# A change to a kernel

A Trainium2 kernel in raw Bass. Each change is traced through the code before it is run; then its result is given, and at the end why.

## The inputs

From the reference program:

~~~python
kernel_name = 'mk_gnn_preln_d4_gnn_r32_c1ab6c'
~~~

The reference program's inputs, by name, type and shape:

~~~text
x: float32 [3125, 128]
src: int32 [103125]
dst: int32 [103125]
edge_type_8: int32 [103125]
L0_gnn_W_root: float32 [128, 128]
L0_gnn_W_rel: float32 [128, 128]
L0_gnn_b_rel: float32 [128]
L0_gnn_gamma: float32 [128]
L0_gnn_beta: float32 [128]
L1_gnn_W_self0: float32 [128, 128]
L1_gnn_W_neigh0: float32 [128, 128]
L1_gnn_b0: float32 [128]
L1_gnn_W_self1: float32 [128, 128]
L1_gnn_W_neigh1: float32 [128, 128]
L1_gnn_b1: float32 [128]
L2_gnn_W_src: float32 [128, 128]
L2_gnn_b_src: float32 [128]
L2_gnn_W_dst: float32 [128, 128]
L2_gnn_b_dst: float32 [128]
L2_gnn_att: float32 [8, 16]
L2_gnn_bias_out: float32 [128]
L2_gnn_ln_gamma: float32 [128]
L2_gnn_ln_beta: float32 [128]
L3_gnn_w1: float32 [8, 128, 128]
L3_gnn_sl1: float32 [128, 128]
L3_gnn_b1: float32 [128]
L3_gnn_w2: float32 [8, 128, 128]
L3_gnn_sl2: float32 [128, 128]
L3_gnn_b2: float32 [128]
~~~

## The kernel

This version passes the check below. Parts that the changes do not touch are left out, as marked.

~~~python
from contextlib import ExitStack
import concourse.bass as bass
# ... lines 3 to 8 stand in the diff
ENG = mybir.EngineType
P = 128
N = 3125
E = 103125
NT = -(-N // P)
NP = NT * P
LAST = N - (NT - 1) * P
ET = -(-E // P)
U = 13
IT = ET // U
BATCHES = ((0, 3), (3, 7), (7, 10), (10, U))
SPAN = ((0, 7), (7, U))
W = 4096 + P
R = 8
HEADS = 8
# ... lines 24 to 26 left out
EPS = 1e-5
BIG = 1e30
LEAD = 4
# ... lines 30 to 35 stand in the diff
        self.eng, self.sem, self.n = eng, sem, 0
    def after(self, *marks):
        if self.n:
            self.eng.wait_ge(self.sem, self.n)
        for sem, n in marks:
            self.eng.wait_ge(sem, n)
        return self.eng
    def need(self, *marks):
        for sem, n in marks:
            self.eng.wait_ge(sem, n)
        return self.eng
    def did(self, ins):
        ins.then_inc(self.sem, 1)
        self.n += 1
        return (self.sem, self.n)
    def now(self):
        return (self.sem, self.n)
class Dma:
    def __init__(self, sem):
        self.sem, self.n = sem, 0
    def did(self, ins):
        ins.then_inc(self.sem, 16)
        self.n += 16
        return (self.sem, self.n)
    def now(self):
        return (self.sem, self.n)
def build(nc, a, out):
    with ExitStack() as ctx:
        def sem(name):
            return ctx.enter_context(nc.semaphore(name))
        def sb(name, shape, dt=F32):
            return ctx.enter_context(nc.sbuf_tensor(name, shape, dt))
        V = Lane(nc.vector, sem("s_dve"))
        A = Lane(nc.scalar, sem("s_act"))
        T = Lane(nc.tensor, sem("s_pe"))
        G = Lane(nc.gpsimd, sem("s_pool"))
        hot_n, mm_n, add_n = sem("s_onehot"), sem("s_product"), sem("s_added")
        tr_n, trc_n, rl_n, lk_n = sem("s_hotT"), sem("s_hotT_copied"), sem("s_relu"), sem("s_leaky")
        lg_n, lgc_n = sem("s_logits"), sem("s_logits_copied")
        s_row = [sem(f"s_row{k}") for k in range(U)]
        s_odd = [sem(f"s_oddrow{k}") for k in range(U)]
        s_win = [sem(f"s_win{k}") for k in range(U)]
        s_save = [sem(f"s_save{g}") for g in range(len(BATCHES))]
        s_lgout = sem("s_logits_out")
        s_lp = [sem("s_probA"), sem("s_probB")]
        s_xe = [sem("s_rowsA"), sem("s_rowsB")]
        msg_n, pb_n = sem("s_msg"), sem("s_pbc")
        hots_n, summed_n = sem("s_round_hots"), sem("s_tile_summed")
        cnt = {}
# ... lines 85 to 90 left out
        X = sb("X", [P, NT, P])
        H = sb("H", [P, NT, P])
        HT = sb("HT", [P, NP])
# ... lines 94 to 106 stand in the diff
        d0 = sb("d0", [P, ET + U + 1], I32)
        d0row = sb("d0row", [1, IT + 1, 16], I32)
        offrow = sb("offrow", [1, IT + 1, 16], I32)
        iota_i = sb("iota_i", [P, P], I32)
# ... lines 111 to 117 stand in the diff
        bcol = {n: sb("c_" + n, [P, 1]) for n in ("L0_b_rel", "L0_gamma", "L0_beta", "L2_att",
                                                    "L3_b1", "L3_b2")}
        bfull = {n: sb("f_" + n, [P, P]) for n in ("L1_b0", "L1_b1", "L2_bias_out",
                                                   "L2_ln_gamma", "L2_ln_beta")}
        w_sd = sb("w_sd", [P, 2 * P])
        b_sd = sb("b_sd", [P, 2 * P])
        attm = sb("attm", [P, HEADS])
# ... lines 125 to 147 stand in the diff
        lg_e = dram("lg_e", [ET * P, HEADS])
        pr_e = dram("pr_e", [ET * P, HEADS])
        s_in = Dma(sem("s_in"))
# ... lines 151 to 177 stand in the diff
                       (w_sd[:, 0:P], "L2_gnn_W_src"), (w_sd[:, P:2 * P], "L2_gnn_W_dst"),
                       (Wt["L3_sl1"], "L3_gnn_sl1"), (Wt["L3_sl2"], "L3_gnn_sl2")):
            s_par.did(nc.sync.dma_start(dst[:, :], a[k]))
# ... lines 181 to 184 left out
        s_par.did(nc.sync.dma_start(bcol["L2_att"][:, :], a["L2_gnn_att"].rearrange("h (c a) -> (h c) a", a=1)))
        for dst, k in ((bfull["L1_b0"], "L1_gnn_b0"), (bfull["L1_b1"], "L1_gnn_b1"),
                       (b_sd[:, 0:P], "L2_gnn_b_src"), (b_sd[:, P:2 * P], "L2_gnn_b_dst"),
# ... lines 188 to 227 stand in the diff
            for g in range(0, NT, per_bank):
                b = 4 + rot[0] % 4
                rot[0] += 1
# ... lines 231 to 253 left out
        def to(dst, view, func=ACT.Copy):
# ... lines 255 to 262 left out
        def plus_row(dst, row, then=None):
# ... lines 264 to 280 left out
            V.did(V.after().tensor_scalar(st["mean"][:, :], st["sum"][:, :], 1.0 / P, None, ALU.mult))
            m = V.did(V.after().tensor_tensor(dst[:, :, :], src[:, :, :], bc(st["mean"][:, :]), ALU.subtract))
# ... lines 283 to 286 left out
            return V.did(V.after(m).reciprocal(st["rstd"][:, :], st["sd"][:, :]))
        def pre_norm():
            normalise(X, H)
# ... lines 290 to 298 stand in the diff
            return nc.vector.tensor_scalar(hot[:, k, :], iota[:, :], rel[:, bass.ds(col, 1)], None, ALU.is_equal)
# ... lines 300 to 309 stand in the diff
        def add_window(k, i, first, base, mmbase, n):
            nc.vector.wait_ge(mm_n, mmbase + i * U + (k + 1))
            nc.vector.wait_ge(add_n, base + i * U + k)
            av = acc[:, 0:n, bass.ds(first, P)]
            pv = pb[k % 4][:, 0:n * P].rearrange("p (a w) -> p a w", a=n)
# ... lines 315 to 359 stand in the diff
            return (s_row if t % (2 * U) < U else s_odd)[t % U]
        def round_hots(i):
# ... lines 362 to 368 stand in the diff
            return zeros_into_banks(start=True, stop=False)
        def sum_in_banks(table, index, ready):
            hots0, summed0 = cnt[hots_n], cnt[summed_n]
            got0 = {s: cnt[s] for s in (*s_row, *s_odd)}
            def gather_rows_of_tiles():
                nc.gpsimd.wait_ge(*tabled)
                nc.gpsimd.wait_ge(*ready)
                nc.gpsimd.wait_ge(mm_n, cnt[mm_n])
                for t in range(ET):
                    nc.gpsimd.wait_ge(summed_n, summed0 + max(0, t - 2 * U + 1))
                    nc.gpsimd.indirect_dma_start(
                        slot(t), None, table[:, :],
                        bass.IndirectOffsetOnAxis(ap=index[:, t:t + 1], axis=0)).then_inc(slot_sem(t), 16)
            def compare_rounds():
                nc.vector.wait_ge(mm_n, cnt[mm_n])
                nc.vector.wait_ge(summed_n, summed0)
# ... lines 385 to 393 stand in the diff
                    skip_runtime_bounds_check_because="clamped on the chip")[1]
            def add_tiles():
                nc.tensor.wait_ge(*placed)
                place = places(0)
                for i in range(IT):
                    nc.tensor.wait_ge(hots_n, hots0 + i + 1)
                    for k in range(U):
                        t = i * U + k
                        nc.tensor.wait_ge(slot_sem(t), got0[slot_sem(t)] + 16 * (t // (2 * U) + 1))
                        nc.tensor.matmul(sums[:, bass.ds(place[k], P)], slot(t), round_hots(i)[:, k, :],
                                         start=False, stop=False).then_inc(summed_n, 1)
                    if i < IT - 1:
                        place = places(i + 1)
            gather_rows_of_tiles()
            compare_rounds()
            add_tiles()
            closed = zeros_into_banks(start=False, stop=True)
            cnt[hots_n] += IT
            cnt[summed_n] += ET
# ... lines 413 to 429 stand in the diff
                lo = j * STRIDE
                n = STRIDE if j < BANKS - 1 else 512
                nc.tensor.matmul(pb[j][:, 0:n], Wt[w][:, :], HT[:, lo:lo + n], start=False, stop=False)
        def relu_of_banks(dst, bias, done):
            b = bcol[bias][:, 0:1]
            head = dst[:, STRIDE:BANKS * STRIDE].rearrange("p (j c) -> p j c", c=STRIDE)[:, :, 0:P]
            A.did(A.after(done).activation(head, bank[:, 0:BANKS - 1, STRIDE:512], ACT.Identity, bias=b))
            A.did(nc.scalar.activation(dst[:, 0:P], pb[0][:, 0:P], ACT.Relu, bias=b))
            mid = dst[:, 0:(BANKS - 1) * STRIDE].rearrange("p (j c) -> p j c", c=STRIDE)[:, :, P:STRIDE]
            A.did(nc.scalar.activation(mid, bank[:, 0:BANKS - 1, P:STRIDE], ACT.Relu, bias=b))
# ... lines 440 to 452 stand in the diff
            s = slice(c * CH, (c + 1) * CH)
            nc.tensor.matmul(pb[b][:, 0:CH], Wt["L0_rel"][:, :], AT[:, s], start=True, stop=False)
# ... lines 455 to 460 left out
        V.did(V.after().tensor_scalar(bn["mean"][:, :], bn["sum"][:, :], 1.0 / N, None, ALU.mult))
        m = V.did(V.after().tensor_scalar(B1T[:, :], B1T[:, :], bn["mean"][:, 0:1], None, ALU.subtract))
# ... lines 463 to 467 left out
        m = V.did(V.after().tensor_tensor(bn["scale"][:, :], bn["rstd"][:, :], bcol["L0_gamma"][:, :], ALU.mult))
        m = A.did(A.after(m).activation(HT[:, :], B1T[:, :], ACT.Relu, bias=bcol["L0_beta"][:, 0:1],
                                        scale=bn["scale"][:, 0:1]))
# ... lines 471 to 509 stand in the diff
        s_tab.did(nc.sync.dma_start(xs_t.rearrange("(t p) d -> p t d", p=P), both[:, :, 0:P]))
        t2 = s_tab.did(nc.sync.dma_start(xd_t[0:NP, :].rearrange("(t p) d -> p t d", p=P), both[:, :, P:2 * P]))
        for q, s in enumerate((*s_save, s_lgout)):
            lo, hi = q * P // (len(s_save) + 1), (q + 1) * P // (len(s_save) + 1)
            nc.sync.dma_start(xd_t[NP + lo:NP + hi, :], ones[lo:hi, :]).then_inc(s, 16)
            cnt[s] += 16
            nc.sync.wait_ge(s, cnt[s])
        tab = s_tab.now()
# ... lines 518 to 520 left out
        def load_window(k, tile):
            first = nc.sync.value_load(d0[0:1, bass.ds(tile, 1)], min_val=0, max_val=N)
# ... lines 523 to 530 stand in the diff
                load_window(k, k).then_inc(s_win[k], 16)
# ... lines 532 to 537 stand in the diff
        A.after()
        def turn_hot(k):
            nc.tensor.transpose(pb[TB[k]][:, 0:P], hot[:, k, :], ident[:, :]).then_inc(tr_n, 1)
        def copy_hot(k):
            nc.scalar.activation(hotT[:, k, :], pb[TB[k]][:, 0:P], ACT.Copy).then_inc(trc_n, 1)
        for k in (0, 1):
            nc.tensor.wait_ge(hot_n, base[hot_n] + k + 1)
# ... lines 545 to 547 left out
        for t in range(ET):
# ... lines 549 to 552 left out
            nc.gpsimd.indirect_dma_start(
                rows[:, k, :], None, xs_t[:, :],
                bass.IndirectOffsetOnAxis(ap=srcs[:, t:t + 1], axis=0)).then_inc(s_row[k], 16)
        for i in range(IT):
            n0 = i * U
            first = first_nodes(ENG.SP, n0 + U)
# ... lines 559 to 690 left out
        base = dict(cnt)
# ... lines 692 to 740 left out
        done = (add_n, cnt[add_n])
# ... lines 742 to 797 left out
        ready = relation_tables(A.now(), s_par.now())
# ... lines 799 to 802 left out
        done = sum_in_banks(rel_t, relidx, ready)
# ... lines 804 to 809 left out
        ready = relation_tables(m, w2)
        own_into_banks("L3_sl2")
        done = sum_in_banks(rel_t, relidx, ready)
# ... lines 813 to 817 left out
        nc.sync.wait_ge(*V.now())
        s_out = Dma(sem("s_out"))
        s_out.did(nc.sync.dma_start(out[0:(NT - 1) * P, :].rearrange("(t p) d -> p t d", p=P), X[:, 0:NT - 1, :]))
        s_out.did(nc.sync.dma_start(out[(NT - 1) * P:N, :], X[0:LAST, NT - 1, :]))
        nc.sync.wait_ge(*s_out.now())
def kernel(**inputs):
# ... lines 824 to 827 left out
    src, dst, typ = (np.ascontiguousarray(inputs[n]) for n in ("src", "dst", "edge_type_8"))
    src = np.concatenate([src, np.zeros(pad, src.dtype)])
# ... lines 830 to 838 stand in the diff
    for n, v in inputs.items():
        if n not in ("src", "dst", "edge_type_8"):
# ... lines 841 to 849 left out
~~~

## The check

Each version is built for the chip and then run in the instruction-level simulator with its race detector on. The run must end, and the outputs must be finite and agree with the reference within bounds. A version can fail by a data race, a semaphore race, a deadlock, NaN or inf, wrong values, a read of memory that it has not written, or a refusal by the build. The simulator fills memory that was never written with NaN and refuses most reads of bytes that still belong to an earlier tile.

## Change 1, to the kernel above

~~~diff
--- before.py
+++ after.py
@@ -3,6 +3,8 @@
 from concourse import mybir
 F32 = mybir.dt.float32
 I32 = mybir.dt.int32
+F16 = mybir.dt.float16
+B16 = mybir.dt.bfloat16
 ALU = mybir.AluOpType
 ACT = mybir.ActivationFunctionType
 AX = mybir.AxisListType
@@ -30,6 +32,24 @@
 STRIDE = 512 - P
 BANKS = 8
 LASTFIRST = NP - P
+HI = NT
+WD = 4
+CELLS = HI * WD
+KT = 7
+STEPS_OF = 19
+SLOTS = STEPS_OF + 1
+EPOCHS = 84
+STEPS = EPOCHS * STEPS_OF
+QUARTER = STEPS // 4
+GROUP = 4
+WINDOWS = EPOCHS // GROUP
+SPANNED = GROUP * STEPS_OF + 1
+CHUNK = 112
+CHUNKS = 7
+DST = CHUNK * WD
+BLOCKS = CHUNK * CHUNKS
+assert EPOCHS % GROUP == 0 and STEPS % 4 == 0 and STEPS >= ET + BLOCKS - 1 and KT * P >= BLOCKS
+assert BLOCKS * WD >= N and SLOTS % 4 == 0 and SLOTS // 4 * CELLS <= 512
 assert ET % U == 0 and ET * P >= E and CH * 4 <= 2048
 class Lane:
     def __init__(self, eng, sem):
@@ -94,13 +114,6 @@
         B1 = sb("B1", [P, NT, P])
         B1T = B1[:, :, :].rearrange("p t d -> p (t d)")
         invdeg = sb("invdeg", [P, NP])
-        acc = sb("acc", [P, 2, W])
-        buffers = sb("edge_buffers", [P, 4, U, P])
-        rows = buffers[:, 0]
-        hot = buffers[:, 1]
-        win = buffers[:, 2]
-        pbc = buffers[:, 3]
-        hotT = pbc
         srcs = sb("srcs", [P, ET + U], I32)
         relidx = sb("relidx", [P, ET + U], I32)
         rel = sb("rel", [P, ET + U])
@@ -111,7 +124,7 @@
         iota = sb("iota", [P, P])
         ident = sb("ident", [P, P])
         ones = sb("ones", [P, P])
-        zeros = sb("zeros", [P, 512], mybir.dt.bfloat16)
+        zeros = sb("zeros", [P, 512], F16)
         Wt = {n: sb("w_" + n, [P, P]) for n in ("L0_rel", "L0_root", "L1_s0", "L1_n0", "L1_s1", "L1_n1",
                                                 "L3_sl1", "L3_sl2")}
         wrel = sb("wrel", [P, R, P])
@@ -125,23 +138,12 @@
         st = {n: sb("st_" + n, [P, NT]) for n in ("sum", "mean", "var", "sd", "rstd")}
         st["sd8"] = sb("st_rden", [P, NT, HEADS])
         bn = {n: sb("bn_" + n, [P, 1]) for n in ("sum", "mean", "ss", "var", "sd", "rstd", "scale")}
-        rl = sb("rl", [P, 3, P])
-        lk = sb("lk", [P, 3, P])
-        lgs = sb("lgs", [P, U * HEADS])
-        prob = sb("prob", [P, U, HEADS])
-        lg = sb("lg", [P, ET, HEADS])
-        fst = sb("fst", [P, ET])
-        lst = sb("lst", [P, ET])
-        dstr = {n: sb("dstr_" + n, [P, ET], I32) for n in ("own", "prev", "next")}
-        car = sb("car", [P, 2 * HEADS])
-        cs = sb("cs", [HEADS, 4, P])
         sums = ctx.enter_context(nc.psum_tensor("sums", [P, BANKS * 512], F32))
         pb = [sums[:, i * 512:(i + 1) * 512] for i in range(BANKS)]
         bank = sums[:, :].rearrange("p (j c) -> p j c", c=512)
-        stage = [b[:, 0:R, :] for b in (rows, hot, win, pbc)]
         def dram(name, shape):
             return nc.dram_tensor(name, shape, F32, kind="Internal").ap()
-        tabs = [dram(f"tab{i}", [NP, P]) for i in range(3)]
+        adj = dram("adj", [P, (KT * P + SPANNED) * CELLS])
         xs_t, xd_t = dram("xs_t", [NP, P]), dram("xd_t", [W, P])
         rel_t = dram("rel_t", [R * NP, P])
         xs_e = dram("xs_e", [IT, P, U, P])
@@ -151,27 +153,55 @@
         s_x = Dma(sem("s_x"))
         s_par = Dma(sem("s_par"))
         mz = V.did(V.after().memset(X[:, NT - 1, :], 0.0))
-        mz2 = V.did(V.after().memset(srcs[:, ET:ET + U], 0))
+        V.did(V.after().memset(srcs[:, ET:ET + U], 0))
         V.did(V.after().memset(rel[:, ET:ET + U], 0.0))
         V.did(V.after().memset(relidx[:, ET:ET + U], 0))
         d0z = V.did(V.after().memset(d0[:, ET:ET + U + 1], 0))
         V.did(V.after().memset(zeros[:, :], 0.0))
         onz = V.did(V.after().memset(ones[:, :], 1.0))
+        dense = ExitStack()
+        def tmp(stack, name, shape, dt=F32):
+            return stack.enter_context(nc.sbuf_tensor(name, shape, dt))
+        los = tmp(dense, "edge_lo", [P, EPOCHS, STEPS_OF], F16)
+        cells = tmp(dense, "edge_cell", [P, EPOCHS, STEPS_OF], F16)
+        iota_lo = tmp(dense, "iota_lo", [P, P, STEPS_OF], F16)
+        iota_cell = tmp(dense, "iota_cell", [P, CELLS], F16)
+        steprow = tmp(dense, "steprow", [1, EPOCHS, 32], I32)
+        epochrow = tmp(dense, "epochrow", [1, WINDOWS, 16], I32)
+        windowrow = tmp(dense, "windowrow", [1, WINDOWS], I32)
+        early = ExitStack()
+        srow = tmp(early, "src_rows", [P, KT, P], I32)
+        drow = tmp(early, "dst_rows", [P, KT, P], I32)
+        dlast = tmp(early, "dst_last", [P, ET], I32)
+        hi_i = tmp(early, "hi_i", [P, 2, KT, P], I32)
+        digits = tmp(early, "digits", [P, 4, KT, P], B16)
+        below = tmp(early, "tiles_below", [P, KT * ET], B16)
+        past = tmp(early, "blocks_past", [P, KT, STEPS], B16)
+        at_tile = past
+        ones16 = tmp(early, "ones16", [P, P], B16)
+        iota_si = tmp(early, "iota_si", [P, STEPS], I32)
+        iota_s = tmp(early, "iota_s", [P, STEPS])
+        iota_ci = tmp(early, "iota_ci", [P, CELLS], I32)
+        pid_i = tmp(early, "pid_i", [P, KT], I32)
+        pid = tmp(early, "pid", [P, KT])
+        first_d = tmp(early, "block_first", [P, KT])
+        starts = tmp(early, "block_starts", [P, KT])
+        bs = tmp(early, "step_block", [P, STEPS])
+        ts = iota_s
+        rels = iota_si[:, :].bitcast(F32)
+        inside = below[:, 0:2 * STEPS].bitcast(F32)
+        b0 = tmp(early, "epoch_block", [1, EPOCHS])
+        nc.sync.wait_ge(*d0z)
+        s_tabin = Dma(sem("s_tabin"))
+        s_tabin.did(nc.sync.dma_start(dlast[:, :], a["dst_last"].to_broadcast([P, ET])))
+        s_tabin.did(nc.sync.dma_start(srow[:, :, :], a["src_rows"]))
+        s_tabin.did(nc.sync.dma_start(drow[:, :, :], a["dst_rows"]))
         nc.sync.wait_ge(*mz)
         s_x.did(nc.sync.dma_start(X[:, 0:NT - 1, :], a["x"][0:(NT - 1) * P, :].rearrange("(t p) d -> p t d", p=P)))
         s_x.did(nc.sync.dma_start(X[0:LAST, NT - 1, :], a["x"][(NT - 1) * P:N, :]))
-        typ = B1T[:, 0:ET].bitcast(I32)
-        dcol = B1T[:, ET:2 * ET].bitcast(I32)
-        nc.sync.wait_ge(*d0z)
-        s_in.did(nc.sync.dma_start(srcs[:, 0:ET], a["src_col"]))
-        s_in.did(nc.sync.dma_start(typ, a["type_col"]))
-        s_in.did(nc.sync.dma_start(dcol, a["dst_col"]))
-        s_in.did(nc.sync.dma_start(d0[:, 0:ET], a["dst_first"].to_broadcast([P, ET])))
-        for n in ("own", "prev", "next"):
-            s_par.did(nc.sync.dma_start(dstr[n][:, :], a["dst_" + n]))
         raw = {"L1_s0": a["L1_gnn_W_self0"], "L1_n0": a["L1_gnn_W_neigh0"],
                "L1_s1": a["L1_gnn_W_self1"], "L1_n1": a["L1_gnn_W_neigh1"]}
-        wraw = {n: win[:, j, :] for j, n in enumerate(raw)}
+        wraw = {n: invdeg[:, j * P:(j + 1) * P] for j, n in enumerate(raw)}
         for n, src in raw.items():
             s_par.did(nc.sync.dma_start(wraw[n], src))
         for dst, k in ((Wt["L0_rel"], "L0_gnn_W_rel"), (Wt["L0_root"], "L0_gnn_W_root"),
@@ -188,40 +218,119 @@
                        (bfull["L2_bias_out"], "L2_gnn_bias_out"), (bfull["L2_ln_gamma"], "L2_gnn_ln_gamma"),
                        (bfull["L2_ln_beta"], "L2_gnn_ln_beta")):
             s_par.did(nc.sync.dma_start(dst[:, :], a[k].rearrange("(a d) -> a d", a=1).to_broadcast([P, P])))
+        s_in.did(nc.sync.dma_start(srcs[:, 0:ET], a["src_col"]))
+        s_in.did(nc.sync.dma_start(relidx[:, 0:ET], a["type_col"]))
+        s_in.did(nc.sync.dma_start(rel[:, 0:ET].bitcast(I32), a["dst_col"]))
+        s_in.did(nc.sync.dma_start(d0[:, 0:ET], a["dst_first"].to_broadcast([P, ET])))
+        pio = G.did(G.after().iota(pid_i[:, :], pattern=[[P, KT]], base=0, channel_multiplier=1))
+        sio = G.did(G.after().iota(iota_si[:, :], pattern=[[1, STEPS]], base=0, channel_multiplier=0))
+        io = G.did(G.after().iota(iota_i[:, :], pattern=[[1, P]], base=0, channel_multiplier=0))
+        cio = G.did(G.after().iota(iota_ci[:, :], pattern=[[1, CELLS]], base=1, channel_multiplier=0))
         G.did(G.after().memset(ident[:, :], 0.0))
         idn = G.did(G.after().affine_select(out=ident[:, :], in_=ident[:, :], compare_op=ALU.not_equal, fill=1.0,
                                             base=0, pattern=[[-1, P]], channel_multiplier=1))
-        io = G.did(G.after().iota(iota_i[:, :], pattern=[[1, P]], base=0, channel_multiplier=0))
         G.did(G.after().memset(attm[:, :], 1.0))
         G.did(G.after().affine_select(out=attm[:, :], in_=attm[:, :], compare_op=ALU.is_ge, fill=0.0,
                                       base=0, pattern=[[-HD, HEADS]], channel_multiplier=1))
         am = G.did(G.after().affine_select(out=attm[:, :], in_=attm[:, :], compare_op=ALU.is_ge, fill=0.0,
                                            base=HD - 1, pattern=[[HD, HEADS]], channel_multiplier=-1))
-        V.did(V.after(io).tensor_copy(iota[:, :], iota_i[:, :]))
-        V.did(V.after(s_in.now()).scalar_tensor_tensor(out=relidx[:, 0:ET], in0=typ, scalar=float(NP),
-                                                       in1=srcs[:, 0:ET], op0=ALU.mult, op1=ALU.add))
-        V.did(V.after().tensor_scalar(d0[:, 0:ET], d0[:, 0:ET], float(LASTFIRST), None, ALU.min))
-        tabled = V.did(V.after().tensor_tensor(rel[:, 0:ET], dcol, d0[:, 0:ET], ALU.subtract))
-        V.did(V.after().tensor_copy(d0row[0:1, :, 0:U], d0[0:1, 0:ET + U].rearrange("p (i k) -> p i k", k=U)))
-        tabled = V.now()
-        off = B1T[0:1, 2 * ET:3 * ET + U]
-        V.did(V.after().tensor_scalar(off, d0[0:1, 0:ET + U], float(STRIDE), None, ALU.is_ge))
-        for j in range(2, BANKS):
-            V.did(V.after().scalar_tensor_tensor(out=off, in0=d0[0:1, 0:ET + U], scalar=float(j * STRIDE),
-                                                 in1=off, op0=ALU.is_ge, op1=ALU.add))
-        V.did(V.after().scalar_tensor_tensor(out=off, in0=off, scalar=float(P),
-                                             in1=d0[0:1, 0:ET + U], op0=ALU.mult, op1=ALU.add))
-        placed = V.did(V.after().tensor_copy(offrow[0:1, :, 0:U], off.rearrange("p (i k) -> p i k", k=U)))
-        V.did(V.after(am, s_par.now()).tensor_scalar(attm[:, :], attm[:, :], bcol["L2_att"][:, 0:1], None, ALU.mult))
-        V.did(V.after().tensor_tensor(fst[:, :], dstr["own"][:, :], dstr["prev"][:, :], ALU.not_equal))
-        V.did(V.after().tensor_tensor(lst[:, :], dstr["own"][:, :], dstr["next"][:, :], ALU.not_equal))
-        T.need(idn, s_par.now())
+        ios = A.did(A.after(sio).activation(iota_s[:, :], iota_si[:, :], ACT.Copy))
+        iof = A.did(A.after(io).activation(iota[:, :], iota_i[:, :], ACT.Copy))
+        A.did(A.after(cio).activation(iota_cell[:, :], iota_ci[:, :], ACT.Copy))
+        A.did(A.after().activation(iota_lo[:, :, :], iota[:, :].unsqueeze(2).to_broadcast([P, P, STEPS_OF]), ACT.Copy))
+        V.did(V.after(pio).tensor_copy(pid[:, :], pid_i[:, :]))
+        V.did(V.after().tensor_scalar(first_d[:, :], pid[:, :], float(WD), None, ALU.mult))
+        V.did(V.after().memset(ones16[:, :], 1.0))
+        V.after(s_tabin.now())
+        for g in range(KT):
+            m = V.did(nc.vector.tensor_scalar(below[:, g * ET:(g + 1) * ET], dlast[:, :], first_d[:, g:g + 1], None, ALU.is_lt))
+        V.did(V.after().tensor_reduce(starts[:, :], below[:, :].rearrange("p (g t) -> p g t", g=KT), AX.X, ALU.add))
+        V.did(V.after().scalar_tensor_tensor(out=starts[:, :], in0=starts[:, :], scalar=float(ET - 1), in1=pid[:, :],
+                                             op0=ALU.min, op1=ALU.add))
+        V.after(ios)
+        for g in range(KT):
+            m = V.did(nc.vector.tensor_scalar(past[:, g, :], iota_s[:, :], starts[:, g:g + 1], None, ALU.is_ge))
+        T.need(m)
+        for j in range(4):
+            for g in range(KT):
+                counted = nc.tensor.matmul(pb[j][:, 0:QUARTER], ones16[:, :], past[:, g, j * QUARTER:(j + 1) * QUARTER],
+                                           start=(g == 0), stop=(g == KT - 1))
+        counted = T.did(counted)
+        def quarters(t):
+            return t.rearrange("p (j c) -> p j c", c=QUARTER)
+        V.did(V.after().tensor_scalar(hi_i[:, 0], srow[:, :, :], 7, None, ALU.arith_shift_right))
+        hs = V.did(V.after().tensor_scalar(hi_i[:, 1], drow[:, :, :], 7, None, ALU.arith_shift_right))
+        A.did(A.after(hs).activation(digits[:, 1], hi_i[:, 0], ACT.Copy))
+        A.did(A.after().activation(digits[:, 3], hi_i[:, 1], ACT.Copy, scale=float(P)))
+        V.did(V.after().scalar_tensor_tensor(out=digits[:, 0], in0=hi_i[:, 0], scalar=-float(P), in1=srow[:, :, :],
+                                             op0=ALU.mult, op1=ALU.add))
+        dg = V.did(V.after().scalar_tensor_tensor(out=digits[:, 2], in0=hi_i[:, 1], scalar=-float(P), in1=drow[:, :, :],
+                                                  op0=ALU.mult, op1=ALU.add))
+        V.did(V.after(counted).tensor_scalar(quarters(bs[:, :]), bank[:, 0:4, 0:QUARTER], -1.0, None, ALU.add))
+        bsd = V.now()
+        V.did(V.after().tensor_tensor(ts[:, :], iota_s[:, :], bs[:, :], ALU.subtract))
+        V.after()
+        for k in range(KT):
+            m = V.did(nc.vector.tensor_scalar(at_tile[:, k, :], ts[:, :], pid[:, k:k + 1], None, ALU.is_equal))
+        T.need(m, A.now(), dg)
+        for b, terms in ((4, (0,)), (0, (1,))):
+            for j in range(4):
+                for k in range(KT):
+                    m = nc.tensor.matmul(pb[b + j][:, 0:QUARTER], digits[:, terms[0], k, :],
+                                         at_tile[:, k, j * QUARTER:(j + 1) * QUARTER],
+                                         start=(k == 0), stop=(k == KT - 1))
+            looked = T.did(m)
+            if b == 4:
+                lod = A.did(A.after(looked).activation(los[:, :, :].rearrange("p e k -> p (e k)")
+                                                       .rearrange("p (j c) -> p j c", c=QUARTER),
+                                                       bank[:, 4:8, 0:QUARTER], ACT.Copy))
+        T.need(lod)
+        for j in range(4):
+            for k in range(KT):
+                for q in (2, 3):
+                    m = nc.tensor.matmul(pb[4 + j][:, 0:QUARTER], digits[:, q, k, :],
+                                         at_tile[:, k, j * QUARTER:(j + 1) * QUARTER],
+                                         start=(k == 0 and q == 2), stop=(k == KT - 1 and q == 3))
+        dsts = T.did(m)
+        bs0 = bs[0:1, :].rearrange("p (e k) -> p e k", k=STEPS_OF)
+        jr = ts[0:1, :].rearrange("p (e k) -> p e k", k=STEPS_OF)
+        step = steprow[0:1, :, 0:STEPS_OF]
+        V.did(V.after().tensor_copy(b0[:, :], bs0[:, :, 0]))
+        V.did(V.after().tensor_tensor(jr, bs0, b0[:, :].unsqueeze(2).to_broadcast([1, EPOCHS, STEPS_OF]), ALU.subtract))
+        V.did(V.after().tensor_scalar(step, jr, float(SLOTS // 4), None, ALU.is_ge))
+        for q in (2, 3):
+            V.did(V.after().scalar_tensor_tensor(out=step, in0=jr, scalar=float(q * SLOTS // 4), in1=step,
+                                                 op0=ALU.is_ge, op1=ALU.add))
+        V.did(V.after().tensor_scalar(jr, jr, float(CELLS), None, ALU.mult))
+        V.did(V.after().scalar_tensor_tensor(out=step, in0=step, scalar=float(512 - SLOTS // 4 * CELLS), in1=jr,
+                                             op0=ALU.mult, op1=ALU.add))
+        b0w = b0[:, :].rearrange("p (w g) -> p w g", g=GROUP)
+        V.did(V.after().tensor_scalar(b0[:, :], b0[:, :], float(CELLS), None, ALU.mult))
+        V.did(V.after().tensor_copy(windowrow[:, :], b0w[:, :, 0]))
+        V.did(V.after().tensor_tensor(epochrow[0:1, :, 0:GROUP], b0w,
+                                      b0w[:, :, 0:1].to_broadcast([1, WINDOWS, GROUP]), ALU.subtract))
+        carry = steprow[0:1, :, STEPS_OF:STEPS_OF + 1].rearrange("p (w g) k -> p w (g k)", g=GROUP)
+        V.did(V.after().tensor_copy(carry[:, :, 1:GROUP], epochrow[0:1, :, 1:GROUP]))
+        V.did(V.after().memset(carry[:, 0:1, 0:1], 0))
+        stepped = V.did(V.after().tensor_tensor(carry[:, 1:WINDOWS, 0], b0w[:, 1:WINDOWS, 0], b0w[:, 0:WINDOWS - 1, 0],
+                                                ALU.subtract))
+        V.did(V.after(dsts).scalar_tensor_tensor(out=quarters(rels), in0=quarters(bs[:, :]), scalar=-float(WD),
+                                                 in1=bank[:, 4:8, 0:QUARTER], op0=ALU.mult, op1=ALU.add))
+        V.did(V.after().tensor_scalar(inside, rels, 0.0, None, ALU.is_ge))
+        V.did(V.after().scalar_tensor_tensor(out=inside, in0=rels, scalar=float(WD), in1=inside,
+                                             op0=ALU.is_lt, op1=ALU.mult))
+        V.did(V.after(looked).scalar_tensor_tensor(out=quarters(rels), in0=bank[:, 0:4, 0:QUARTER], scalar=float(WD),
+                                                   in1=quarters(rels), op0=ALU.mult, op1=ALU.add))
+        celled = V.did(V.after().scalar_tensor_tensor(out=cells[:, :, :].rearrange("p e k -> p (e k)"), in0=rels,
+                                                      scalar=1.0, in1=inside, op0=ALU.add, op1=ALU.mult))
+        T.need(idn, s_par.now(), celled)
         for j, n in enumerate(raw):
             tw = T.did(nc.tensor.transpose(pb[4][:, j * P:(j + 1) * P], wraw[n], ident[:, :]))
         A.need(tw)
         for j, n in enumerate(raw):
             A.did(nc.scalar.activation(Wt[n][:, :], pb[4][:, j * P:(j + 1) * P], ACT.Copy))
         wt_ready = A.now()
+        V.did(V.after(am, s_par.now()).tensor_scalar(attm[:, :], attm[:, :], bcol["L2_att"][:, 0:1], None, ALU.mult))
         last_evac = {b: wt_ready for b in (4, 5, 6, 7)}
         rot = [0]
         def groups(per_bank=4):
@@ -290,9 +399,6 @@
             return V.did(V.after().scalar_tensor_tensor(out=H[:, :, :], in0=H[:, :, :], scalar=0.0,
                                                         in1=bc(st["rstd"][:, :]), op0=ALU.max, op1=ALU.mult))
         s_tab = Dma(sem("s_tab"))
-        def write_table(tab, src, mark):
-            nc.sync.wait_ge(*mark)
-            return s_tab.did(nc.sync.dma_start(tab.rearrange("(t p) d -> p t d", p=P), src[:, :, :]))
         def batch_of(k):
             return next(b for b, (lo, hi) in enumerate(BATCHES) if lo <= k < hi)
         def one_hot(k, col):
@@ -300,10 +406,6 @@
         def first_hots():
             for k in range(LEAD):
                 one_hot(k, k).then_inc(hot_n, 1)
-        def clear_acc(n):
-            ins = V.after().memset(acc[:, 0:n, 0:NP + P], 0.0)
-            ins.then_inc(add_n, 1)
-            cnt[add_n] += 1
         def first_nodes(eng, tile):
             row = d0row[0:1, tile // U, 0:U]
             return nc.values_load_multi_w_load_instructions(row, engines=(eng,), min_val=0, max_val=N)[1]
@@ -315,45 +417,6 @@
             nc.vector.tensor_tensor(av, av, pv, ALU.add).then_inc(add_n, 1)
         def bank_free(k, i, base):
             nc.tensor.wait_ge(add_n, base + i * U + (k - 3 if k else 0))
-        def gather_rows(table, index):
-            for t in range(ET):
-                k = t % U
-                if t >= U:
-                    nc.gpsimd.wait_ge(mm_n, cnt[mm_n] + t - U + 1)
-                nc.gpsimd.indirect_dma_start(
-                    rows[:, k, :], None, table[:, :],
-                    bass.IndirectOffsetOnAxis(ap=index[:, t:t + 1], axis=0)).then_inc(s_row[k], 16)
-        def edge_sum(table, index, ready, with_degree=False, beside=None):
-            n = 2 if with_degree else 1
-            clear_acc(n)
-            nc.gpsimd.wait_ge(*tabled)
-            nc.gpsimd.wait_ge(*ready)
-            nc.gpsimd.wait_ge(mm_n, cnt[mm_n])
-            gather_rows(table, index)
-            V.after()
-            first_hots()
-            if beside:
-                beside()
-            base = {s: cnt[s] for s in (hot_n, mm_n, add_n, *s_row)}
-            for i in range(IT):
-                first = first_nodes(ENG.DVE, i * U)
-                for k in range(U):
-                    nc.tensor.wait_ge(hot_n, base[hot_n] + i * U + (k + 1))
-                    bank_free(k, i, base[add_n])
-                    nc.tensor.wait_ge(s_row[k], base[s_row[k]] + i * 16 + 16)
-                    m = nc.tensor.matmul(pb[k % 4][:, 0:P], rows[:, k, :], hot[:, k, :], start=True, stop=True)
-                    if with_degree:
-                        m = nc.tensor.matmul(pb[k % 4][:, P:2 * P], ones[:, :], hot[:, k, :], start=True, stop=True)
-                    m.then_inc(mm_n, 1)
-                    one_hot((k + LEAD) % U, i * U + (k + LEAD)).then_inc(hot_n, 1)
-                    add_window(k, i, first[k], base[add_n], base[mm_n], n)
-            cnt[hot_n] += ET + LEAD
-            cnt[mm_n] += ET
-            cnt[add_n] += ET
-            for s in s_row:
-                cnt[s] += 16 * IT
-            V.need((add_n, cnt[add_n]), (hot_n, cnt[hot_n]))
-            return (add_n, cnt[add_n])
         def slot(t):
             return (rows if t % (2 * U) < U else win)[:, t % U, :]
         def slot_sem(t):
@@ -362,7 +425,8 @@
             return (hot, pbc)[i % 2]
         def zeros_into_banks(start, stop):
             for j in range(BANKS):
-                m = nc.tensor.matmul(pb[j], zeros[:, 0:P], zeros[:, :], start=start, stop=stop)
+                w = 1 if stop else 512
+                m = nc.tensor.matmul(pb[j][:, 0:w], zeros[:, 0:P], zeros[:, 0:w], start=start, stop=stop)
             return T.did(m)
         def clear_banks():
             T.need(A.now(), V.now())
@@ -385,9 +449,11 @@
                 for i in range(IT):
                     if i > 1:
                         nc.vector.wait_ge(summed_n, summed0 + (i - 1) * U)
-                    nc.vector.tensor_tensor(round_hots(i)[:, :, :], iota[:, :].unsqueeze(1).to_broadcast([P, U, P]),
-                                            rel[:, i * U:(i + 1) * U].unsqueeze(2).to_broadcast([P, U, P]),
-                                            ALU.is_equal).then_inc(hots_n, 1)
+                    for k in range(U):
+                        t = i * U + k
+                        made = nc.vector.tensor_scalar(round_hots(i)[:, k, :], iota[:, :], rel[:, t:t + 1], None,
+                                                       ALU.is_equal)
+                    made.then_inc(hots_n, 1)
             def places(i):
                 return nc.values_load_multi_w_load_instructions(
                     offrow[0:1, i, 0:U], engines=(ENG.PE,), min_val=0, max_val=BANKS * 512 - P,
@@ -413,17 +479,6 @@
             for s in (*s_row, *s_odd):
                 cnt[s] += 16 * (IT // 2)
             return closed
-        def mean_of_banks(done, j):
-            lo = j * STRIDE
-            w = STRIDE if j < BANKS - 1 else 512
-            av = AT[:, lo:lo + w]
-            m = A.did(A.after(done).activation(av, pb[j][:, 0:w], ACT.Copy))
-            V.after(m)
-            if j:
-                head = AT[:, lo:lo + P]
-                V.did(nc.vector.tensor_tensor(head, head, pb[j - 1][:, STRIDE:512], ALU.add))
-                V.after()
-            return V.did(nc.vector.tensor_tensor(av, av, invdeg[:, lo:lo + w], ALU.mult))
         def own_into_banks(w):
             clear_banks()
             for j in range(BANKS):
@@ -440,13 +495,156 @@
             t = A.did(nc.scalar.activation(dst[:, (BANKS - 1) * STRIDE + P:NP], pb[BANKS - 1][:, P:512], ACT.Relu, bias=b))
             m = V.did(V.after(t).tensor_tensor(head, head, bank[:, 1:BANKS, 0:P], ALU.add))
             return A.did(A.after(m).activation(head, head, ACT.Relu))
-        AT = acc[:, 0, 0:NP]
-        DG = acc[:, 1, 0:NP]
+        early.close()
         V.need(s_x.now())
         h = pre_norm()
-        tab = write_table(tabs[0], H, h)
+        build = ExitStack()
+        filled = [tmp(build, f"adj_window{j}", [P, SPANNED * CELLS]) for j in (0, 1)]
+        hot_lo = [tmp(build, f"hot_lo{j}", [P, P, STEPS_OF], F16) for j in (0, 1)]
+        hot_cell = [tmp(build, f"hot_cell{j}", [P, STEPS_OF, CELLS], F16) for j in (0, 1)]
+        G.need(V.now(), T.now(), A.now())
+        wiped = [G.did(nc.gpsimd.memset(filled[j][:, :], 0.0)) for j in (0, 1)]
+        ehot_n, estep_n, ebuilt_n, eout_n = sem("s_epoch_hots"), sem("s_epoch_steps"), sem("s_epoch_built"), sem("s_epoch_out")
+        s_adj = sem("s_adj_stored")
+        def compare_epochs():
+            V.after()
+            for e in range(EPOCHS):
+                if e > 1:
+                    nc.vector.wait_ge(estep_n, e - 1)
+                nc.vector.tensor_tensor(hot_lo[e % 2][:, :, :], iota_lo[:, :, :],
+                                        los[:, e, :].unsqueeze(1).to_broadcast([P, P, STEPS_OF]), ALU.is_equal)
+                nc.vector.tensor_tensor(hot_cell[e % 2][:, :, :],
+                                        iota_cell[:, :].unsqueeze(1).to_broadcast([P, STEPS_OF, CELLS]),
+                                        cells[:, e, :].unsqueeze(2).to_broadcast([P, STEPS_OF, CELLS]),
+                                        ALU.is_equal).then_inc(ehot_n, 1)
+        def count_edges():
+            T.need(stepped, A.now())
+            for e in range(EPOCHS):
+                half = sums[:, (e % 2) * 2048:(e % 2 + 1) * 2048]
+                place = nc.values_load_multi_w_load_instructions(
+                    steprow[0:1, e, 0:SLOTS], engines=(ENG.PE,), min_val=0, max_val=(SPANNED - 1) * CELLS,
+                    skip_runtime_bounds_check_because="made on the chip from counts")[1]
+                place = [nc.s_assert_within(v, 0, 2048 - CELLS, skip_runtime_bounds_check_because="made on the chip")
+                         for v in place[:STEPS_OF]] + [place[STEPS_OF]]
+                if e > 1:
+                    nc.tensor.wait_ge(eout_n, e - 1)
+                for j in range(4):
+                    nc.tensor.matmul(half[:, j * 512:j * 512 + SLOTS // 4 * CELLS], zeros[:, 0:P],
+                                     zeros[:, 0:SLOTS // 4 * CELLS], start=True, stop=False)
+                nc.tensor.wait_ge(ehot_n, e + 1)
+                for k in range(STEPS_OF):
+                    m = nc.tensor.matmul(half[:, bass.ds(place[k], CELLS)], hot_lo[e % 2][:, :, k], hot_cell[e % 2][:, k, :],
+                                         start=False, stop=False)
+                m.then_inc(estep_n, 1)
+                if e:
+                    nc.tensor.wait_ge(eout_n, e)
+                    nc.tensor.matmul(half[:, 0:CELLS], ident[:, :],
+                                     filled[(e - 1) // GROUP % 2][:, bass.ds(place[STEPS_OF], CELLS)],
+                                     start=False, stop=False)
+                for j in range(4):
+                    m = nc.tensor.matmul(half[:, j * 512:j * 512 + 1], zeros[:, 0:P], zeros[:, 0:1], start=False, stop=True)
+                m.then_inc(ebuilt_n, 1)
+        def move_out():
+            A.need(stepped)
+            for w in range(WINDOWS):
+                at = nc.values_load_multi_w_load_instructions(
+                    epochrow[0:1, w, 0:GROUP], engines=(ENG.Activation,), min_val=0,
+                    max_val=(SPANNED - SLOTS) * CELLS, skip_runtime_bounds_check_because="made on the chip from counts")[1]
+                if w < 2:
+                    nc.scalar.wait_ge(*wiped[w])
+                else:
+                    nc.scalar.wait_ge(s_adj, 16 * (w - 1))
+                for g in range(GROUP):
+                    e = w * GROUP + g
+                    nc.scalar.wait_ge(ebuilt_n, e + 1)
+                    if e:
+                        nc.scalar.wait_ge(eout_n, e)
+                    nc.scalar.activation(
+                        filled[w % 2][:, bass.ds(at[g], SLOTS * CELLS)].rearrange("p (a c) -> p a c", a=4),
+                        bank[:, (e % 2) * 4:(e % 2) * 4 + 4, 0:SLOTS // 4 * CELLS], ACT.Copy).then_inc(eout_n, 1)
+        def store_windows():
+            nc.sync.wait_ge(*stepped)
+            for w in range(WINDOWS):
+                first = nc.sync.value_load(windowrow[0:1, w:w + 1], min_val=0, max_val=KT * P * CELLS)
+                nc.sync.wait_ge(eout_n, GROUP * (w + 1))
+                if w:
+                    nc.sync.wait_ge(s_adj, 16 * w)
+                nc.sync.dma_start(adj[:, bass.ds(first, SPANNED * CELLS)], filled[w % 2][:, :]).then_inc(s_adj, 16)
+        compare_epochs()
+        count_edges()
+        move_out()
+        store_windows()
+        T.need((ebuilt_n, EPOCHS), (eout_n, EPOCHS))
+        A.need((eout_n, EPOCHS))
+        V.need((estep_n, EPOCHS), (eout_n, EPOCHS))
+        build.close()
+        dense.close()
+        dense = ExitStack()
+        held = [tmp(dense, f"adj_chunk{j}", [P, CHUNK, HI, WD]) for j in (0, 1)]
+        AT = tmp(dense, "sumsT", [P, NP])
+        dsum = tmp(dense, "degree_parts", [P, CHUNK, WD])
+        s_held = [Dma(sem("s_chunk0")), Dma(sem("s_chunk1"))]
+        nc.sync.wait_ge(s_adj, 16 * WINDOWS)
+        nc.sync.wait_ge(eout_n, EPOCHS)
+        nc.sync.wait_ge(ehot_n, EPOCHS)
+        nc.sync.wait_ge(ebuilt_n, EPOCHS)
+        def load_chunk(c, b, *marks):
+            for mark in marks:
+                nc.sync.wait_ge(*mark)
+            s_held[b].did(nc.sync.dma_start(held[b][:, :, :, :].rearrange("p b h w -> p (b h w)"),
+                                            adj[:, c * CHUNK * CELLS:(c + 1) * CHUNK * CELLS]))
+        def aggregate(order, first, tables, drained, evict, beside=None):
+            for n, c in enumerate(order):
+                b = (first + n) % 2
+                T.need(s_held[b].now(), drained[n % 2])
+                ps = pb[n % 2][:, 0:DST]
+                for hi in range(HI):
+                    m = nc.tensor.matmul(ps.rearrange("p (b w) -> p b w", w=WD), tables[:, hi, :], held[b][:, :, hi, :],
+                                         start=(hi == 0), stop=(hi == HI - 1))
+                m = T.did(m)
+                extra = beside(c, b) if beside else m
+                if n + 2 < len(order):
+                    load_chunk(order[n + 2], b, m, extra)
+                drained[n % 2] = evict(c, ps, m)
+            return drained
+        def dst_of(t, c):
+            return t[:, c * DST:(c + 1) * DST]
+        def keep(c, ps, m):
+            A.need(m)
+            return A.did(nc.scalar.activation(dst_of(AT, c), ps, ACT.Copy))
+        def keep_mean(c, ps, m):
+            V.need(m)
+            return V.did(nc.vector.tensor_tensor(dst_of(AT, c), ps, dst_of(invdeg, c), ALU.mult))
+        def degrees(c, b):
+            V.after(s_held[b].now())
+            m = V.did(nc.vector.tensor_reduce(dsum[:, :, :], held[b][:, :, :, :].rearrange("p b h w -> p b w h"), AX.X, ALU.add))
+            T.need(m, V.now())
+            t = T.did(nc.tensor.matmul(pb[2][:, 0:DST], ones[:, :], dsum[:, :, :].rearrange("p b w -> p (b w)"),
+                                       start=True, stop=True))
+            V.did(V.after(t).tensor_scalar(dst_of(invdeg, c), pb[2][:, 0:DST], 1.0, None, ALU.max))
+            V.did(V.after().reciprocal(dst_of(invdeg, c), dst_of(invdeg, c)))
+            return m
+        load_chunk(0, 0)
+        load_chunk(1, 1)
         turn(lambda t: H[:, t, :], to(HT, cols_of), h)
-        summed = edge_sum(tabs[0], srcs, tab, with_degree=True)
+        V.did(V.after().memset(AT[:, BLOCKS * WD:NP], 0.0))
+        A.need(V.now())
+        drained = aggregate(range(CHUNKS), 0, H, [A.now(), A.now()], keep, degrees)
+        load_chunk(0, 1, T.now(), V.now())
+        summed = A.now()
+        nc.vector.wait_ge(*s_in.now())
+        V.did(V.after().scalar_tensor_tensor(out=relidx[:, 0:ET], in0=relidx[:, 0:ET], scalar=float(NP),
+                                             in1=srcs[:, 0:ET], op0=ALU.mult, op1=ALU.add))
+        V.did(V.after().tensor_scalar(d0[:, 0:ET], d0[:, 0:ET], float(LASTFIRST), None, ALU.min))
+        V.did(V.after().tensor_tensor(rel[:, 0:ET], rel[:, 0:ET].bitcast(I32), d0[:, 0:ET], ALU.subtract))
+        tabled = V.did(V.after().tensor_copy(d0row[0:1, :, 0:U], d0[0:1, 0:ET + U].rearrange("p (i k) -> p i k", k=U)))
+        place, firsts = offrow[0:1, :, 0:U], d0row[0:1, :, 0:U]
+        V.did(V.after().tensor_scalar(place, firsts, float(STRIDE), None, ALU.is_ge))
+        for j in range(2, BANKS):
+            V.did(V.after().scalar_tensor_tensor(out=place, in0=firsts, scalar=float(j * STRIDE),
+                                                 in1=place, op0=ALU.is_ge, op1=ALU.add))
+        placed = V.did(V.after().scalar_tensor_tensor(out=place, in0=place, scalar=float(P),
+                                                      in1=firsts, op0=ALU.mult, op1=ALU.add))
         for c in range(NCH):
             b = 4 + c % 4
             T.need(last_evac[b], A.now(), summed)
@@ -471,39 +669,54 @@
         turn(lambda t: HT[:, t * P:(t + 1) * P], add_to_x, m)
         h = pre_norm()
         A.need(T.now())
-        tab = write_table(tabs[1], H, h)
         turn(lambda t: H[:, t, :], to(HT, cols_of), h)
-        clear_banks()
-        V.did(V.after().tensor_scalar(invdeg[:, :], DG, 1.0, None, ALU.max))
-        V.did(V.after().reciprocal(invdeg[:, :], invdeg[:, :]))
-        done = sum_in_banks(tabs[1], srcs, tab)
-        V.need(tab)
-        for j in range(BANKS):
-            mean = mean_of_banks(done, j)
-        for b in (4, 5, 6, 7):
-            last_evac[b] = mean
+        T.need(h)
+        drained = aggregate((6, 0, 1, 2, 3, 4, 5), 0, H, [A.now(), A.now()], keep_mean)
+        mean = V.now()
+        load_chunk(0, 1, T.now())
         def relu_rows(tiles, m):
             A.did(A.after(m).activation(tiles_of(H, tiles), tiles_of(H, tiles), ACT.Relu))
             return m
         product([(AT, Wt["L1_n0"][:, :]), (HT, Wt["L1_s0"][:, :])], plus_row(H, bfull["L1_b0"], relu_rows), mean)
-        tab = write_table(tabs[2], H, A.now())
         A.need(T.now())
         turn(lambda t: H[:, t, :], to(HT, cols_of), A.now())
-        V.need(T.now())
-        clear_banks()
-        V.did(V.after().tensor_tensor(X[:, :, :], X[:, :, :],
-                                      bfull["L1_b1"][:, :].unsqueeze(1).to_broadcast([P, NT, P]), ALU.add))
-        done = sum_in_banks(tabs[2], srcs, tab)
-        for j in range(BANKS):
-            mean = mean_of_banks(done, j)
-        for b in (4, 5, 6, 7):
-            last_evac[b] = mean
+        V.did(V.after(T.now()).tensor_tensor(X[:, :, :], X[:, :, :],
+                                             bfull["L1_b1"][:, :].unsqueeze(1).to_broadcast([P, NT, P]), ALU.add))
+        T.need(A.now())
+        drained = aggregate((5, 0, 1, 2, 3, 4, 6), 0, H, [A.now(), A.now()], keep_mean)
+        mean = V.now()
         product([(AT, Wt["L1_n1"][:, :]), (HT, Wt["L1_s1"][:, :])], add_to_x, mean)
-        V.need(tab)
         h = pre_norm()
         A.need(T.now())
         turn(lambda t: H[:, t, :], to(HT, cols_of), h)
+        V.need(T.now())
+        dense.close()
+        acc = sb("acc", [P, 2, W])
+        buffers = sb("edge_buffers", [P, 4, U, P])
+        rows = buffers[:, 0]
+        hot = buffers[:, 1]
+        win = buffers[:, 2]
+        pbc = buffers[:, 3]
+        hotT = pbc
+        stage = [b[:, 0:R, :] for b in (rows, hot, win, pbc)]
+        rl = sb("rl", [P, 3, P])
+        lk = sb("lk", [P, 3, P])
+        lgs = sb("lgs", [P, U * HEADS])
+        prob = sb("prob", [P, U, HEADS])
+        lg = sb("lg", [P, ET, HEADS])
+        fst = sb("fst", [P, ET])
+        lst = sb("lst", [P, ET])
+        dstr = {n: sb("dstr_" + n, [P, ET], I32) for n in ("own", "prev", "next")}
+        car = sb("car", [P, 2 * HEADS])
+        cs = sb("cs", [HEADS, 4, P])
+        AT = acc[:, 0, 0:NP]
+        DG = acc[:, 1, 0:NP]
         both = acc[:, :, :].rearrange("p a w -> p (a w)")[:, 0:NT * 2 * P].rearrange("p (t d) -> p t d", d=2 * P)
+        s_dstr = Dma(sem("s_dstr"))
+        nc.sync.wait_ge(*T.now())
+        nc.sync.wait_ge(*V.now())
+        for n in ("own", "prev", "next"):
+            s_dstr.did(nc.sync.dma_start(dstr[n][:, :], a["dst_" + n]))
         V.need(T.now())
         product([(HT, w_sd[:, :])], plus_row(both, b_sd), A.now(), per_bank=2)
         nc.sync.wait_ge(*V.now())
@@ -523,8 +736,6 @@
             return nc.sync.dma_start(win[:, k, :], xd_t[bass.ds(first, P), :])
         nc.gpsimd.wait_ge(*tab)
         nc.sync.wait_ge(*tab)
-        nc.sync.wait_ge(summed_n, cnt[summed_n])
-        nc.gpsimd.wait_ge(summed_n, cnt[summed_n])
         nc.tensor.wait_ge(*A.now())
         with nc.allow_non_contiguous_dma(reason="window rows"):
             for k in range(U):
@@ -532,6 +743,8 @@
                 cnt[s_win[k]] += 16
         V.after()
         first_hots()
+        V.did(V.after(s_dstr.now()).tensor_tensor(fst[:, :], dstr["own"][:, :], dstr["prev"][:, :], ALU.not_equal))
+        V.did(V.after().tensor_tensor(lst[:, :], dstr["own"][:, :], dstr["next"][:, :], ALU.not_equal))
         V.did(V.after(T.now()).tensor_tensor(H[:, :, :], H[:, :, :],
                                              bfull["L2_bias_out"][:, :].unsqueeze(1).to_broadcast([P, NT, P]), ALU.add))
         base = dict(cnt)
@@ -830,9 +1043,13 @@
     typ = np.concatenate([typ, np.zeros(pad, typ.dtype)])
     dst = np.concatenate([dst, np.full(pad, N, dst.dtype)])
     end = np.full(1, -1, dst.dtype)
+    def by_tile(v, fill):
+        return np.concatenate([v, np.full((KT * P - ET) * P, fill, v.dtype)]).reshape(KT, P, P).transpose(1, 0, 2)
     arrays = {
         "src_col": src.reshape(ET, P).T, "type_col": typ.reshape(ET, P).T, "dst_col": dst.reshape(ET, P).T,
-        "dst_first": dst[::P][None, :], "dst_own": dst.reshape(P, ET),
+        "dst_first": dst[::P][None, :], "dst_last": dst[P - 1::P][None, :],
+        "src_rows": by_tile(src, 0), "dst_rows": by_tile(dst, N),
+        "dst_own": dst.reshape(P, ET),
         "dst_prev": np.concatenate([end, dst[:-1]]).reshape(P, ET),
         "dst_next": np.concatenate([dst[1:], end]).reshape(P, ET),
     }
~~~

### Trace

1. Hunks in order.
- Constants: F16/B16, then CELLS=100, STEPS_OF=19, SLOTS=20, EPOCHS=84, STEPS=1596, QUARTER=399, WINDOWS=21, SPANNED=77, CHUNK=112, DST=448, BLOCKS=784.
- `acc`, `buffers`, `rl`, `lg`, `dstr` and others move late; `zeros` becomes fp16; `tabs` becomes `adj`.
- Stacks `dense` and `early`; new DMAs; `wraw` moves into `invdeg`; indices land in `relidx`, `rel`, `d0`.
- New step tables through banks 0-7.
- `write_table`, `clear_acc`, `edge_sum`, `mean_of_banks` go.
- The closing zero matmul narrows to one column; round hots become 13 `tensor_scalar`.
- Epoch build: `filled`, `hot_lo`, `hot_cell`, five semaphores, `adj`.
- `aggregate` over `held`, banks 0-2; L0 and L1 use it.
- Late allocation, `s_dstr`, dropped `summed_n` waits, host arrays.

2. Asserts: ET=806, so ET+BLOCKS-1=1589 ≤ 1596; 896 ≥ 784; 784*4=3136 ≥ 3125; 5*100 ≤ 512. All hold.

3. Space. Persistent named tensors: five of 12800, three of 3276, 3280, 2*4032, 2048, 1024, 8192, 2560, 2048 and small ones, about 102428 bytes. The first `dense` is 23628 and `early` about 78600: 204.7 kB. `build` is 78928: 205.0 kB. The second `dense` is 2*44800+12800+1792=104192: 206620. The Trainium skill gives about 208 KiB usable, leaving about 6,000 bytes. Lines 85-90 are left out. It fits on what is printed.

4. Step table values. `starts` = min(tiles with last dst below 4b, 805)+b, and `bs` = count(starts ≤ s)-1. Step 0 gives block 0, tile 0. At s=1595, blocks 784-790 have starts 1589-1595, so bs=790 and ts=805. Each (block, tile) pair appears once; `inside` masks edges of other blocks to cell 0, which `iota_cell` (base 1) never matches. Digits: low <128, high*128 ≤ 3072 with five significant bits, exact in bf16.

5. Are the aliases safe? `at_tile = past`: the PE reads `past` for `counted`, and V waits `V.after(counted)` before writing. `ts = iota_s` is rewritten by V alone after its ACT writer `ios`. `rels` sits on `iota_si`, whose ACT reader is `ios`. `inside` uses 3192 of 5642 bf16 elements of `below`, read only by V. No overlap is unordered.

6. Banks in setup. Counts occupy 0-3, and V's read precedes `T.need(m, A.now(), dg)`, so the b=0 lookup overwrites read banks. Banks 4-7 go to ACT for `los`; `T.need(lod)` precedes the dst lookup. V reads 4-7, then 0-3, then sets `celled`, which the weight transposes await. Each V instruction here has one PSUM input. Closed.

7. `iota` moved from DVE to ACT. Who orders V's readers? T waits `A.now()` (including `iota_lo`) before the lookup, and V waits `dsts`. That ordering also covers `los`.

8. Epoch placement. jr=0 gives 0; jr=5 gives 500+12=512; jr=18 gives 1800+36=1836, within 1948. Carry: for g=1..3 it is the offset from this window; for g=0 it is `b0w[w]-b0w[w-1]`, used with `filled[(e-1)//GROUP%2]`. The largest offset is 76*100, ending at 7700, the buffer's end. If all 19 steps advance, the carry is slot 19, which the 500-column zero matmul wrote.

9. Epoch semaphores. e=0: PE zeros banks 0-3, waits hot 1, adds 19 products, closes, ebuilt=1; ACT copies, eout=1. e=1: banks 4-7, waits eout 1, carry, ebuilt=2. e=40: PE waits eout 39 before reusing banks 0-3, last used by epoch 38; V waited estep 39 before overwriting buffer 0. e=83: carry waits eout 83, then ACT raises 84. No wait needs its own successor.

10. Could `filled` reuse expose stale data? ACT for w≥2 waits `s_adj` 16*(w-1), store w-2 complete. Its stale tail goes into `adj`, but store w+1 starts inside w's valid range and covers 77 blocks, and stores are serial through `s_adj` 16*w. After the last window only blocks above 790 are stale, beyond 784. The carry reader of the old buffer precedes the `ebuilt` that ACT awaits. Unwritten cells were memset to zero.

11. `early` to `build` reuse: G waits V, T and A before the memset; V writes `hot_lo` after waiting `dsts`, the last PE read of `early`. `build`/`dense` to `held`: sync waits `s_adj`, `eout_n`, `ehot_n` and `ebuilt_n` at their finals, covering `los`, `iota_lo`, `steprow`, `epochrow` and the hots. The V memset at the tail of `AT` falls on `hot_cell` bytes, whose PE reads finished at `estep_n` = EPOCHS, which V awaits.

12. Chunk order. The first pass leaves chunk 6 in buffer 0, then chunk 0 loads into 1; order (6,0,1,...) starts at buffer 0 and fits. It ends with chunk 5 in 0; the third order (5,0,...) fits. Reloads wait `m` and, with `degrees`, V's reduce. `dsum` is rewritten only after V awaited the last ones product. Bank 2 is safe by `T.need(m, V.now())`.

13. The third aggregate's `drained` names only A, while V evicted banks 0 and 1 before. Is that a bank race? The L1 product waits `mean = V.now()` on PE ahead of it, so the queue has waited on V. The lookalike resolves.

14. `AT` columns 3136-3199: memset zero, passed through `A.need(V.now())` to PE. `invdeg` beyond 3136 is not read. Padding edges add to column 3125, outside the first N rows.

15. `rel` in place: int32 bits read, fp32 written at the same address, one V instruction, elementwise. `relidx` and `d0` come after `s_in` on V; `place` in `offrow` equals the old computation. Gathers later use `srcs` behind `tab`, which follows V.

16. Late buffers. Sync waits T and V before `dstr`; V waits T before `both`; sync and gpsimd wait `tab` before `win` and `rows`. The removed `summed_n` waits guarded an earlier use of those slots that no longer exists. `cnt` setup is in left-out lines.

17. One-column closing: PE completes in order, and `done` marks the last bank's matmul, so all columns have landed. The Trainium skill says `last_mm` has no effect on hardware and allows synchronised partial reads; whether the simulator objects to a narrow close is not shown. Round hots: the mark sits on the last of 13, and the skill calls the DVE queue strict FIFO.

18. Weighing. Values, reuse and waits all close. The riskiest new access is the `held` load over the old epoch tables, closed by `nc.sync.wait_ge(ebuilt_n, EPOCHS)` and its neighbours. Residual doubt lies in builder handling of size-changing bitcasts, 20 live PE registers and space margin. The forecast is a pass.

Verdict before the run: it passes the check (chance of passing: 77 in 100).

### Result

The version passed the check. It also gave the right result on a Trainium2 chip.

## Why change 1 passed

A near version read memory that it had not written, or went out of bounds:

~~~text
RuntimeError: Attempt to read data for sbuf tensor adj_window0 (id: 82) accessed memory that's potentially conflicting with
  - digits (line 164, 
~~~

From that version to this one:

~~~diff
--- before.py
+++ after.py
@@ -503,4 +503,6 @@
         hot_lo = [tmp(build, f"hot_lo{j}", [P, P, STEPS_OF], F16) for j in (0, 1)]
         hot_cell = [tmp(build, f"hot_cell{j}", [P, STEPS_OF, CELLS], F16) for j in (0, 1)]
+        G.need(V.now(), T.now(), A.now())
+        wiped = [G.did(nc.gpsimd.memset(filled[j][:, :], 0.0)) for j in (0, 1)]
         ehot_n, estep_n, ebuilt_n, eout_n = sem("s_epoch_hots"), sem("s_epoch_steps"), sem("s_epoch_built"), sem("s_epoch_out")
         s_adj = sem("s_adj_stored")
@@ -549,5 +551,7 @@
                     epochrow[0:1, w, 0:GROUP], engines=(ENG.Activation,), min_val=0,
                     max_val=(SPANNED - SLOTS) * CELLS, skip_runtime_bounds_check_because="made on the chip from counts")[1]
-                if w > 1:
+                if w < 2:
+                    nc.scalar.wait_ge(*wiped[w])
+                else:
                     nc.scalar.wait_ge(s_adj, 16 * (w - 1))
                 for g in range(GROUP):
@@ -571,5 +575,5 @@
         move_out()
         store_windows()
-        T.need((ebuilt_n, EPOCHS))
+        T.need((ebuilt_n, EPOCHS), (eout_n, EPOCHS))
         A.need((eout_n, EPOCHS))
         V.need((estep_n, EPOCHS), (eout_n, EPOCHS))
@@ -670,5 +674,5 @@
         drained = aggregate((6, 0, 1, 2, 3, 4, 5), 0, H, [A.now(), A.now()], keep_mean)
         mean = V.now()
-        load_chunk(0, 0, T.now())
+        load_chunk(0, 1, T.now())
         def relu_rows(tiles, m):
             A.did(A.after(m).activation(tiles_of(H, tiles), tiles_of(H, tiles), ACT.Relu))
~~~

The weakest place is the window store. `adj[:, bass.ds(first, SPANNED * CELLS)]` takes all 77 slots of `filled`, but ACT writes only 20 slots per epoch at `at[g]`. Four epochs reach slot 77 only if the fourth starts at 57, that is, if every step of the first three epochs moves to a new block. The step table has 1595 moves and only 790 advance a block, so windows that full cannot be the rule.

`filled` lies over the closed `early` tensors. The near version lacked the two memsets and `nc.scalar.wait_ge(*wiped[w])`. Its message names `adj_window0` against `digits`; by the printed shapes and allocation order, `digits` covers about slots 43 to 61 of that buffer. The reader is likely the store DMA, since the carry matmul stays inside slots already copied. `wiped` gives every byte an owner, and `G.need(V.now(), T.now(), A.now())` orders the wipe after the last users of `early`.

The deciding rule is the check's: most reads of bytes that still belong to an earlier tile are refused. On a chip the stale tail would probably be harmless, because the next store rewrites it and blocks past 784 are never loaded (not run).

The trace in hindsight. Step 10 decided it: unwritten cells were memset, and later stores rewrite any stale tail; step 11 adds the wait before the wipe. Step 3 stopped early: its 206620 is right, but the late set (`acc` to `cs`, 108344 bytes) on 102428 makes 210772, leaving at most about 2,000 of about 212,800, so the tightest stage went unsummed. Step 13 relies on the left-out body of `product`, and step 3 on unseen allocations. Step 9 and step 11 do not mention PE's own `(eout_n, EPOCHS)` wait before banks are reused. Step 12 correctly recounts the buffer parity that `load_chunk(0, 1, T.now())` needs. The run settles the doubts over bitcasts, PE registers, space and, for the simulator and the chip result alike, the one-column close.

To carry over. When a buffer placed over freed tensors is filled in data-dependent pieces but stored whole, count the bytes the pieces can leave unwritten. Then find the write that covers them and the wait that orders it after the old tensors' users.
